# A change to a kernel

A Trainium2 kernel in raw Bass. Each change is traced through the code before it is run; then its result is given, and at the end why.

## The inputs

The reference program's inputs, by name, type and shape:

~~~text
x: float32 [4, 512, 512]
ctx_2048: float32 [4, 64, 512]
mask_BxSxS2_ff0: float32 [4, 512, 64]
g_xattn: float32 [2]
g_ffn: float32 [2]
L0_xattn_wq: float32 [512, 2048]
L0_xattn_wk: float32 [512, 512]
L0_xattn_wv: float32 [512, 512]
L0_xattn_wo: float32 [2048, 512]
L0_xattn_wk_ctx: float32 [512, 512]
L0_xattn_wv_ctx: float32 [512, 512]
L0_xattn_q_norm_w: float32 [128]
L0_xattn_k_norm_w: float32 [128]
L0_ffn_gate_w: float32 [16, 512]
L0_ffn_w_gate: float32 [16, 512, 352]
L0_ffn_w_up: float32 [16, 512, 352]
L0_ffn_w_down: float32 [16, 352, 512]
L0_ffn_sw_gate: float32 [512, 704]
L0_ffn_sw_up: float32 [512, 704]
L0_ffn_sw_down: float32 [704, 512]
L1_xattn_wq: float32 [512, 512]
L1_xattn_bq: float32 [512]
L1_xattn_wk: float32 [512, 512]
L1_xattn_bk: float32 [512]
L1_xattn_wv: float32 [512, 512]
L1_xattn_bv: float32 [512]
L1_xattn_wo: float32 [512, 512]
L1_xattn_bo: float32 [512]
L1_ffn_w1: float32 [2048, 512]
L1_ffn_g1: float32 [512]
L1_ffn_w2: float32 [2048, 512]
L1_ffn_g2: float32 [512]
L1_ffn_w3: float32 [512, 2048]
L1_ffn_g3: float32 [2048]
~~~

## The kernel

This version passes the check below. Parts that the changes do not touch are left out, as marked.

~~~python
from contextlib import ExitStack
import numpy as np
import concourse.bass as bass
from concourse import mybir
F32 = mybir.dt.float32
F32R = mybir.dt.float32r
BF16 = mybir.dt.bfloat16
F16 = mybir.dt.float16
I32 = mybir.dt.int32
ALU = mybir.AluOpType
ACT = mybir.ActivationFunctionType
AX = mybir.AxisListType
P = 128
B = 4
L = 512
D = 512
KD = D // P
NT = B * L // P
BT = L // P
T = 64
HD = 128
KVH = 4
GH = 4
KEYS = T + L
E = 16
TOPK = 4
I = 352
IS = 704
CAP = 256
EXPERT_TILES = -(-I // P)
H1 = 16
D1 = D // H1
F1 = 2048
# ... lines 34 to 36 left out
BIG = 1536.0
ROUND = 12582912.0 + 0x6600
def low_half(ap):
    return ap.bitcast(F16).rearrange("p (n two) -> p n two", two=2)[:, :, 0]
class Chain:
    def __init__(self, eng, sem):
        self.eng, self.sem, self.before, self.count = eng, sem, 0, 0
    def base(self, before):
        self.before, self.count = before, 0
    def link(self, ins):
        self.count += 1
        ins.then_inc(self.sem, 1)
    def order(self):
        self.eng.wait_ge(self.sem, self.before + self.count)
class Scope:
    def __init__(self, nc, ctx, stage):
        self.nc, self.ctx, self.stage, self.sems = nc, ctx, stage, []
        ctx.callback(self.clear)
    def clear(self):
        self.nc.clear_and_free_semaphores(self.sems)
        self.nc.all_engine_barrier()
    def sb(self, name, shape, dt=F32):
        return self.ctx.enter_context(self.nc.sbuf_tensor(f"{self.stage}_{name}", shape, dt))
    def ps(self, name, shape, dt=F32):
        return self.ctx.enter_context(self.nc.psum_tensor(f"{self.stage}_{name}", shape, dt))
    def sem(self, name):
        self.sems.append(self.nc.alloc_semaphore(f"{self.stage}_{name}"))
        return self.sems[-1]
# ... lines 65 to 70 left out
def attention0_stage(nc, x, ident, tri, gates, xT, x_in, ctx_in, wq_in, wk_in, wv_in, wo_in, wkc_in, wvc_in, qw_in, kw_in, g_xattn, g_ffn,
# ... lines 72 to 95 left out
    NH = GH + 1
# ... lines 97 to 159 left out
    def keys(t):
        return T + P * (t % BT + 1)
    def par(t):
        return t // BT % 2
    with ExitStack() as ctx:
        s_ = Scope(nc, ctx, "a0")
        raw = s_.sb("raw", [P, KD, 512])
        whi = s_.sb("whi", [P, 2, KD, 512], F32R)
        wlo = s_.sb("wlo", [P, 2, KD, 512], F32R)
# ... lines 169 to 171 left out
        sw = {n: s_.sb(f"sin_{n}", [P, BT, 2, HD // 2]) for n in "qk"}
# ... lines 173 to 185 left out
        sq = s_.sb("sq", [P, NH, HD])
# ... lines 187 to 192 left out
        ssc, msc, src = (s_.sb(n, [P, 2, KVH]) for n in ("ssc", "msc", "src"))
# ... lines 194 to 201 left out
        ctx_raw = qa[:].rearrange("p u h d -> p (u h d)")[:, 0:2 * D].rearrange("p (t d) -> p t d", t=2)
        wkv = pw[:].rearrange("p u n -> p (u n)").rearrange("p (k a n) -> p k a n", k=KD, a=2)
        even, odd = (pr[u][:].rearrange("p h n -> p (h n)") for u in range(2))
        ctxT = [home.rearrange("p (k n) -> p k n", k=KD) for home in (even[:, 0:D], tern[:].rearrange("p u n -> p (u n)").bitcast(F32))]
# ... lines 206 to 212 left out
        S = s_.ps("S", [P, 4, 512])
        TR = s_.ps("TR", [P, 2, 512])
        A = s_.ps("A", [P, 2, 512])
        ctx_loaded, tab_loaded, raw_loaded = s_.sem("ctx_loaded"), s_.sem("tab_loaded"), s_.sem("raw_loaded")
# ... lines 217 to 221 left out
        x_loaded = [s_.sem(f"x_loaded{b}") for b in range(B)]
# ... lines 223 to 241 left out
        SPLIT = KEYS // 2
# ... lines 243 to 628 left out
                        sem, count = {"P": (pT_ready, turn(before[2])), "T": (qT_ready, tile), "K": (kT_ready, tile),
                                      "Z": (ctx_copied, tile), "R": (xT_ready, tile), "H": (ck_copied, tile)}[before[0]]
# ... lines 631 to 745 left out
def ffn0_front_stage(nc, x, ident, tri, gates, gate_in, consts, sg_in, su_in, sd_in, ex_raw, ex_loaded, ex_weights,
                     xn_dram, y_dram, ids, slot_weight, xg, gathered):
    IT = [P] * 5 + [IS - 5 * P]
    AT = [sum(IT[:j]) for j in range(len(IT))]
    NI = len(IT)
    R0 = IT[0]
    NE = NT * E
    RING = 4
    NS = CAP // P
# ... lines 755 to 757 left out
    with ExitStack() as ctx:
        s = Scope(nc, ctx, "m")
        gh, gl, uh, ul = (ctx.enter_context(nc.sbuf_tensor(f"m_{q}", [P, KD, IS], F32R, side="right"))
                          for q in ("gh", "gl", "uh", "ul"))
        dh, dl = (s.sb(q, [R0, NI, D], F32R) for q in ("dh", "dl"))
        with ExitStack() as early:
            landing = early.enter_context(nc.sbuf_tensor("m_landing", [P, 2, NI * L], F32))
        midh, midl = (s.sb(q, [P, NI, L], F32R) for q in ("midh", "midl"))
        raw = [landing[:, z, 0:KD * IS].rearrange("p (k n) -> p k n", k=KD) for z in range(2)]
# ... lines 767 to 769 left out
        sil, mid = (s.sb(q, [P, 2, L]) for q in ("sil", "mid"))
# ... lines 771 to 780 left out
        lg, pm, mask, rank, valid, part, pos, eq, tmp, wgt = (s.sb(q, [P, NT, E]) for q in (
            "lg", "pm", "mask", "rank", "valid", "part", "pos", "eq", "tmp", "wgt"))
        half = lg
# ... lines 784 to 789 left out
        ones = s.sb("ones", [P, NE])
        red, inv = s.sb("red", [P, NT]), s.sb("inv", [P, NT])
# ... lines 792 to 800 left out
        DN = s.ps("DN", [P, 2, 512])
        LG = s.ps("LG", [P, 512])
        R = s.ps("R", [P, 512])
        w_loaded = [[s.sem(f"w_loaded{j}{k}") for k in range(KD)] for j in range(2)]
# ... lines 805 to 810 left out
        turned, copied, gw_turned, gw_ready, lg_ready = (s.sem(q) for q in ("turned", "copied", "gw_turned", "gw_ready", "lg_ready"))
        x_hi, x_lo, gu_full, silu_done, mid_done, mid_hi, mid_lo, dn_full, x_done = (s.sem(q) for q in (
            "x_hi", "x_lo", "gu_full", "silu_done", "mid_done", "mid_hi", "mid_lo", "dn_full", "x_done"))
# ... lines 814 to 854 left out
            def _(pool):
                pool.wait_ge(half_ready, 1)
                for i in range(NT):
                    pool.wait_ge(var_ready, i + 1)
                    pool.tensor_tensor(rstd[:, i % 2], veps[:, i % 2], mhalf[:], ALU.pow).then_inc(rstd_ready, 1)
                for r in range(RING):
                    pool.wait_ge(stored[r], 16 * NT // RING)
                pool.wait_ge(ids_ready, 1)
                for e in range(2):
                    for t in range(NS):
                        pool.indirect_dma_start(out=xg[:, e, t], out_offset=None, in_=xn_dram,
                                                in_offset=bass.IndirectOffsetOnAxis(ap=ids[:, NS * e + t:NS * e + t + 1], axis=0)).then_inc(gathered[e], 16)
# ... lines 867 to 1000 left out
                def step(ins):
                    c.link(ins)
                    c.order()
# ... lines 1004 to 1190 left out
    return (side[:, 0:gu].rearrange("p (k n) -> p k n", k=KD), side[:, gu:2 * gu].rearrange("p (k n) -> p k n", k=KD),
            side[:, 2 * gu:2 * gu + EXPERT_TILES * D].rearrange("p (k n) -> p k n", k=EXPERT_TILES))
def load_expert(sp, raw, loaded, e, wg_in, wu_in, wd_in):
    g, up, d = expert_parts(raw)
    for dst, src in ((g, wg_in), (up, wu_in)):
        sp.dma_start(dst, src[bass.ds(e, 1)].rearrange("o (k p) n -> p (o k) n", p=P)).then_inc(loaded, 16)
    wd = wd_in[bass.ds(e, 1)].rearrange("o i n -> (o i) n")
# ... lines 1198 to 1204 stand in the diff
    GU = KD * I
    FULL = 2 * GU + (NI - 1) * D
    TAIL = IT[-1][1]
# ... lines 1208 to 1225 stand in the diff
        dn_full, dn_copied = s.sem("dn_full"), s.sem("dn_copied")
        def pieces(j):
            if j < 2:
                return [(slice(0, P), slice(j * GU, (j + 1) * GU))]
            return [(slice(0, P), slice(2 * GU, FULL)), (slice(0, TAIL), slice(FULL, FULL + D))]
        with nc.Block() as block:
            @block.sync
            def _(sp):
                for e in range(2, E):
                    sp.wait_ge(gu_lo, 2 * (e - 1))
# ... lines 1236 to 1241 stand in the diff
                    return bass.IndirectOffsetOnAxis(ap=ids[:, NS * e + t:NS * e + t + 1], axis=0)
                def gather(e):
                    pool.wait_ge(x_turned, e - 1)
                    for t in range(NS):
                        pool.indirect_dma_start(out=xg[:, e % 2, t], out_offset=None, in_=xn_dram,
                                                in_offset=slots(e, t)).then_inc(gathered[e % 2], 16)
# ... lines 1248 to 1253 left out
                def add(e):
                    if e > 0:
                        pool.wait_ge(added, 16 * NS * e)
                    for t in range(NS):
                        pool.wait_ge(dn_copied, NS * e + t + 1)
                        pool.indirect_dma_start(out=y_dram, out_offset=slots(e, t), in_=eo[:, e % 2, t], in_offset=None,
                                                compute_op=ALU.add).then_inc(added, 16)
                split_lo(0)
                for e in range(E):
                    if e + 2 < E:
                        gather(e + 2)
                    if e + 1 < E:
# ... lines 1266 to 1271 stand in the diff
                def turn(e):
                    pe.wait_ge(gathered[e % 2], 16 * NS * (e // 2 + 1))
                    if e >= 1:
                        pe.wait_ge(x_lo, e)
                    for t in range(NS):
# ... lines 1277 to 1282 stand in the diff
                    gh, uh, dh = expert_parts(whi[u])
                    gl, ul, dl = expert_parts(wlo[u])
                    pe.wait_ge(x_lo, e + 1)
                    for t, (i0, rows) in enumerate(IT):
                        n = NI * e + t
                        if n >= 2:
                            pe.wait_ge(mid_done, n - 1)
                        for side, (wh, wl) in enumerate(((gh, gl), (uh, ul))):
                            if t == 0:
                                pe.wait_ge(gu_lo, 2 * e + side + 1)
                            for k in range(KD):
# ... lines 1294 to 1299 stand in the diff
                    for t in range(NS):
                        if e >= 1:
                            pe.wait_ge(dn_copied, NS * (e - 1) + t + 1)
                        for k, (i0, rows) in enumerate(IT):
                            if t == 0:
                                pe.wait_ge(mid_lo, NI * e + k + 1)
                            tok = slice(t * P, (t + 1) * P)
# ... lines 1307 to 1314 stand in the diff
                        if e >= 2:
                            act.wait_ge(dn_full, NS * (e - 1))
                    for q, cs in pieces(j):
                        last = act.activation(whi[e % 2][q, cs], raw[q, e % 2, cs], ACT.Copy)
                    last.then_inc(whi_ready, 1)
                def split_x(e):
# ... lines 1321 to 1333 left out
                for e in range(E):
                    for t, (i0, rows) in enumerate(IT):
                        n = NI * e + t
                        act.wait_ge(gu_full, n + 1)
                        if n >= 2:
                            act.wait_ge(mid_done, n - 1)
                        act.activation(sil[0:rows, n % 2], GUP[0:rows, n % 2, 0], ACT.Silu).then_inc(silu_done, 1)
                        act.wait_ge(mid_done, n + 1)
                        if t == 0 and e >= 2:
                            act.wait_ge(dn_full, NS * (e - 1))
# ... lines 1344 to 1352 stand in the diff
                    ve.wait_ge(x_hi, e + 1)
                    for t in range(NS):
                        tok = slice(t * P, (t + 1) * P)
                        last = ve.tensor_tensor(xgl[:, e % 2, :, tok], TR[:, t].rearrange("p (k t) -> p k t", k=KD),
                                                xgh[:, e % 2, :, tok].bitcast(F32), ALU.subtract)
                    last.then_inc(x_lo, 1)
                def split_down(e):
                    ve.wait_ge(whi_ready, NW * e + NW)
# ... lines 1361 to 1368 stand in the diff
                        ve.wait_ge(silu_done, n + 1)
                        ve.tensor_tensor(mid[0:rows, n % 2], GUP[0:rows, n % 2, 1], sil[0:rows, n % 2], ALU.mult).then_inc(mid_done, 1)
# ... lines 1371 to 1538 stand in the diff
    DVE_ORDER = "b0 D0 o0 M0 x0 Y0 N0 m0"
    POOL_ORDER = "B0 s0 p0 A0"
    AHEAD = {"PE": {"T": 2, "Q": 1, "K": 1, "S": 0, "P": -1, "V": -1, "U": -2, "Y": -2},
             "ACT": {"c": 3, "v": 3, "q": 2, "i": 1, "k": 1, "e": 0, "t": -1, "O": -1},
             "DVE": {"b": 3, "m": 3, "x": 2, "D": 0, "M": 0, "N": -1, "o": -2, "Y": -2},
             "POOL": {"B": 2, "p": 3, "s": 0, "A": -2}}
# ... lines 1545 to 1552 left out
    with ExitStack() as ctx:
        s_ = Scope(nc, ctx, "a1")
        ident_h = s_.sb("ident_h", [P, P], F16)
        half, mhalf, big = s_.sb("half", [P, 1]), s_.sb("mhalf", [P, 1]), s_.sb("big", [P, 1])
# ... lines 1557 to 1568 left out
        inv = s_.sb("inv", [P, H1 // 2, 2])
# ... lines 1570 to 1582 left out
        const_ready, dve = s_.sem("const_ready"), s_.sem("dve")
# ... lines 1584 to 1589 left out
        biased, x_done, turned = s_.sem("biased"), s_.sem("x_done"), s_.sem("turned")
        with nc.Block() as block:
            @block.sync
            def _(sp):
                prefetch(sp, turned)
            @block.gpsimd
            def _(pool):
                pool.wait_ge(const_ready, 6)
                def do(name, n, s):
                    u = s % 2
                    if name == "B":
                        pool.wait_ge(cx_ready, s + 1)
                        pool.tensor_tensor(x[:, s], x[:, s], gbo[:], ALU.add).then_inc(biased, 1)
                    if name == "p":
                        pool.wait_ge(var_ready, s + 1)
                        if s > 1:
                            pool.wait_ge(m_ready, 2 * (s - 1))
                        pool.tensor_tensor(root[:, u], var[:, u], half[:], ALU.pow).then_inc(root_ready, 1)
                        pool.tensor_tensor(unroot[:, u], var[:, u], mhalf[:], ALU.pow).then_inc(root_ready, 1)
                    if name == "s":
                        pool.wait_ge(max_ready, s + 1)
                        pool.tensor_tensor(p[:, u], p[:, u], pm[:, u].unsqueeze(2).broadcast_to([P, H1, T]), ALU.subtract).then_inc(centred, 1)
                    if name == "A":
                        pool.wait_ge(y_ready, s + 1)
                        pool.wait_ge(biased, s + 1)
                        pool.tensor_tensor(x[:, s], x[:, s], y[:, u], ALU.add).then_inc(x_done, 1)
                walk("POOL", POOL_ORDER, do)
# ... lines 1617 to 1665 left out
                def link(ins):
                    c.link(ins)
                    c.order()
# ... lines 1669 to 1825 left out
        ident_h = s_.sb("ident_h", [P, P], F16)
        big = s_.sb("big", [P, 1])
        half, mhalf, vbias, sbias = s_.sb("half", [P, 1]), s_.sb("mhalf", [P, 1]), s_.sb("vbias", [P, 1]), s_.sb("sbias", [P, 1])
# ... lines 1829 to 1850 left out
        const_ready, dve = s_.sem("const_ready"), s_.sem("dve")
# ... lines 1852 to 1872 left out
            def _(sp):
                out_rows = out.rearrange("b t d -> (b t) d")
                for s in range(NT):
                    sp.wait_ge(x_done, s + 1)
                    sp.dma_start(out_rows[s * P:(s + 1) * P, :], x[:, s]).then_inc(stored, 16)
                sp.wait_ge(stored, 16 * NT)
            @block.gpsimd
            def _(pool):
                pool.wait_ge(const_ready, 10)
                def do(name, n, s):
                    u = s % 2
                    if name == "h":
                        pool.wait_ge(h_ready, NC * s + n + 1)
                        if s > 1:
                            pool.wait_ge(hq_ready, 2 * (s - 2) + n // 2 + 1)
                        pool.tensor_tensor(hg[:, u, part(n)], h[:, u, part(n)], g3[:, part(n)], ALU.mult).then_inc(hg_ready, 1)
                    if name == "y":
                        pool.wait_ge(cx_ready, s + 1)
                        if s > 1:
                            pool.wait_ge(xq_ready, 2 * (s - 2) + n + 1)
                        pool.tensor_tensor(y[:, u, n], cx[:, u], g12[:, n], ALU.mult).then_inc(y_ready, 1)
                    if name == "t":
                        pool.wait_ge(ss_ready, s + 1)
                        pool.tensor_tensor(rooth[:, u], ssum[:, u], half[:], ALU.pow).then_inc(rooth_ready, 1)
                        pool.tensor_tensor(unrooth[:, u], ssum[:, u], mhalf[:], ALU.pow).then_inc(rooth_ready, 1)
                    if name == "p":
                        pool.wait_ge(var_ready, s + 1)
                        pool.tensor_tensor(root[:, u], var4[:, u], half[:], ALU.pow).then_inc(root_ready, 1)
                        pool.tensor_tensor(unroot[:, u], var4[:, u], mhalf[:], ALU.pow).then_inc(root_ready, 1)
                walk(POOL_ORDER, do)
# ... lines 1903 to 1949 left out
                def link(ins):
                    c.link(ins)
                    c.order()
# ... lines 1953 to 1980 left out
                        ve.tensor_scalar(xqT[:, u].rearrange("p k t -> p (k t)"), TB[:, TB_USE["T", s, 0] % 2], BIG, None,
                                         ALU.subtract).then_inc(xq_copied, 1)
# ... lines 1983 to 2048 left out
def build(nc, a, consts, out):
    with ExitStack() as ctx:
        def sb(scope, name, shape, dt=F32):
            return scope.enter_context(nc.sbuf_tensor(name, shape, dt))
        x = sb(ctx, "x_res", [P, NT, D])
        ident = sb(ctx, "ident_f32", [P, P])
        tri = sb(ctx, "tri_f32", [P, P])
        gates = sb(ctx, "gates", [P, 4])
        mean, at = sb(ctx, "mean", [P, 3]), sb(ctx, "at", [P, 3])
        tern_dram = [nc.dram_tensor(f"tern{j}", shape, BF16).ap() for j, shape in enumerate(((F1, D), (F1, D), (D, F1)))]
# ... lines 2059 to 2067 left out
        xn_dram = nc.dram_tensor("xn_rows", (NT * P + CAP, D), F32).ap()
        y_dram = nc.dram_tensor("y_rows", (NT * P + CAP, D), F32).ap()
        bridge, kept = ctx.enter_context(ExitStack()), ctx.enter_context(ExitStack())
        added = ctx.enter_context(nc.semaphore("expert_added"))
        att_loaded = [ctx.enter_context(nc.semaphore(f"att_loaded{j}")) for j in range(6)]
        x_loaded = [ctx.enter_context(nc.semaphore(f"x_loaded{b}")) for b in range(B)]
        with ExitStack() as layer:
            RAW, OUT = [P, 2, 2 * KD * I + EXPERT_TILES * D], [P, 2, CAP // P, D]
            with nc.sbuf_tensor("expert_out", OUT, F32, side="right") as eo, nc.sbuf_tensor("expert_raw", RAW, F32, side="right") as raw:
                pass
            ids = sb(kept, "ids", [P, E * CAP // P], I32)
            slot_weight = sb(kept, "slot_weight", [P, E * CAP // P])
            xg = sb(kept, "xg", [P, 2, CAP // P, D])
            shared = Scope(nc, layer, "ex")
            loaded = [shared.sem(f"loaded{u}") for u in range(2)]
            gathered = [shared.sem(f"gathered{u}") for u in range(2)]
            weights = (a["L0_ffn_w_gate"], a["L0_ffn_w_up"], a["L0_ffn_w_down"])
            ffn0_front_stage(nc, x, ident, tri, gates, a["L0_ffn_gate_w"], consts, a["L0_ffn_sw_gate"], a["L0_ffn_sw_up"],
                             a["L0_ffn_sw_down"], raw, loaded, weights, xn_dram, y_dram, ids, slot_weight, xg, gathered)
            ctx_raw, bv, gbo = sb(kept, "ctx_raw", [P, 2, D]), sb(kept, "bv", [P, D]), sb(kept, "gbo", [P, D])
            bq, bk = sb(kept, "bq", [P, KD]), sb(kept, "bk", [P, KD])
            def load_attention1(sp):
                sp.dma_start(ctx_raw[:], a["ctx_2048"].rearrange("b t d -> (b t) d").rearrange("(t p) d -> p t d", p=P)).then_inc(att_loaded[4], 16)
                for j, w in enumerate(("wk", "wv", "wq", "wo")):
                    sp.dma_start(x[:, j * KD:(j + 1) * KD], a[f"L1_xattn_{w}"].rearrange("(o p) c -> p o c", p=P)).then_inc(att_loaded[j], 16)
                with nc.allow_non_contiguous_dma(reason="one bias column per partition"):
                    sp.dma_start(bk[:], a["L1_xattn_bk"].rearrange("(o p) -> p o", p=P)).then_inc(att_loaded[5], 16)
# ... lines 2095 to 2126 stand in the diff
    inv = (1.0 / np.float32(10000.0) ** (np.arange(0, HD, 2, dtype=np.float32) / np.float32(HD))).astype(np.float32)
    ang = np.outer(np.arange(L, dtype=np.float32), inv).astype(np.float32)
    ang = np.concatenate([ang, ang], -1)
    sign = np.where(np.arange(HD) < HD // 2, -1.0, 1.0).astype(np.float32)
    q = np.arange(P)
    NS = CAP // P
    parts = np.zeros((P, NT, 5))
# ... lines 2134 to 2165 left out
~~~

## The check

Each version is built for the chip and then run in the instruction-level simulator with its race detector on. The run must end, and the outputs must be finite and agree with the reference within bounds. A version can fail by a data race, a semaphore race, a deadlock, NaN or inf, wrong values, a read of memory that it has not written, or a refusal by the build. The simulator fills memory that was never written with NaN and refuses most reads of bytes that still belong to an earlier tile.

## Change 1, to the kernel above

~~~diff
--- before.py
+++ after.py
@@ -1198,7 +1198,8 @@
     full = (EXPERT_TILES - 1) * P
     sp.dma_start(d[:, 0:EXPERT_TILES - 1], wd[0:full].rearrange("(k p) n -> p k n", p=P)).then_inc(loaded, 16)
     sp.dma_start(d[0:I - full, EXPERT_TILES - 1], wd[full:I]).then_inc(loaded, 16)
-def experts_stage(nc, ident, xn_dram, y_dram, wg_in, wu_in, wd_in, raw, loaded, ids, slot_weight, xg, gathered, eo, added, load_next):
+def experts_stage(nc, ident, xn_dram, y_dram, wg_in, wu_in, wd_in, raw, loaded, ids, slot_weight, xg, gathered, eo, added, load_next,
+                  homes, attention, x, mean, at, gates, mask_in, att_loaded, x_loaded):
     IT = [(0, 128), (128, 128), (256, 96)]
     NI = len(IT)
     NS = CAP // P
@@ -1208,18 +1209,31 @@
     NW = 3
     with ExitStack() as ctx:
         s = Scope(nc, ctx, "e")
-        whi = [s.sb(f"whi{u}", [P, 2 * GU + NI * D], F32R) for u in range(2)]
-        wlo = [s.sb(f"wlo{u}", [P, 2 * GU + NI * D], F32R) for u in range(2)]
-        xgh = s.sb("xgh", [P, 2, KD, CAP], F32R)
-        xgl = s.sb("xgl", [P, 2, KD, CAP], F32R)
-        sil = s.sb("sil", [P, 2, CAP])
-        midh = s.sb("midh", [P, 2, NI, CAP], F32R)
-        midl = s.sb("midl", [P, 2, NI, CAP], F32R)
-        TR = s.ps("TR", [P, NS, 512])
-        GUP = s.ps("GUP", [P, 2, 2, CAP])
-        DN = s.ps("DN", [P, NS, 512])
-        MID = s.ps("MID", [P, 2, 512])
+        whi, wlo, xgh, xgl, sil, midh, midl = homes["sbuf"]
+        TR, GUP, MID, DN = homes["psum"]
         mid = MID[:, :, 0:CAP]
+        wT, sq, gsw, mask, kbd, vbd, ctx_raw, bk, bv, bq, gbo, amax, sw, inv, ident_h, scalars = attention
+        att_turns = s.ps("att_turns", [P, 2, 512])
+        M = s.ps("M", [P, 2, 512])
+        TRB = s.ps("TRB", [P, 2, 1024], F16)
+        w_raw = x[:].rearrange("p (j o) d -> p j o d", j=4)
+        kvT = raw[:, 0, 0:2 * KD * D].rearrange("p (w k n) -> p w k n", w=2, k=KD)
+        ones, nbig = raw[:, 0, 2 * KD * D:2 * KD * D + P], raw[:, 0, 2 * KD * D + P:2 * KD * D + P + 1]
+        wi = raw[:, 1, 0:2 * KD * D].rearrange("p (w o n) -> p w o n", w=2, o=KD)
+        ctxT = xg[:, 0].rearrange("p t d -> p (t d)").rearrange("p (k n) -> p k n", k=KD)
+        vs = xg[:, 1]
+        diag = ctx_raw[:, 0].rearrange("p (o n) -> p o n", o=KD)
+        one_m, ratio, lu, um, lnu = (scalars[:, j] for j in range(5))
+        SCALE = float(np.float32(1.0 / np.sqrt(D1)))
+        TURNS = [(ctx_raw[:, t], ctxT[:, :, t * P:(t + 1) * P]) for t in range(2)]
+        TURNS += [(w_raw[:, w, o], kvT[:, w, :, o * P:(o + 1) * P]) for w in range(2) for o in range(KD)]
+        ACT_TURNS, DVE_TURNS = (0, 1, 2, 3, 6, 8), (4, 5, 7, 9)
+        *w_loaded, ctx_loaded, bias_loaded = att_loaded
+        const_ready, ones_ready, quant_ready, diag_ready = s.sem("const_ready"), s.sem("ones_ready"), s.sem("quant_ready"), s.sem("diag_ready")
+        tr_full, tr_act, tr_dve, trb_full, trb_act, trb_dve = (s.sem(q) for q in (
+            "tr_full", "tr_act", "tr_dve", "trb_full", "trb_act", "trb_dve"))
+        m_full, m_act, m_dve, mask_loaded, lu_ready, ln_ready, dve = (s.sem(q) for q in (
+            "m_full", "m_act", "m_dve", "mask_loaded", "lu_ready", "ln_ready", "dve"))
         whi_ready, gu_lo, down_lo = s.sem("whi_ready"), s.sem("gu_lo"), s.sem("down_lo")
         x_turned, x_hi, x_lo = s.sem("x_turned"), s.sem("x_hi"), s.sem("x_lo")
         gu_full, silu_done, mid_done, mid_hi, mid_lo = (s.sem(q) for q in ("gu_full", "silu_done", "mid_done", "mid_hi", "mid_lo"))
@@ -1236,6 +1250,15 @@
                     sp.wait_ge(down_lo, e - 1)
                     load_expert(sp, raw[:, e % 2], loaded[e % 2], e, wg_in, wu_in, wd_in)
                 load_next(sp)
+                sp.wait_ge(dn_full, NS * E)
+                sp.dma_start(mask[:], mask_in.rearrange("b t k -> (b t) k").rearrange("(s p) k -> p s k", p=P)).then_inc(mask_loaded, 16)
+                sp.wait_ge(tr_full, len(TURNS))
+                sp.wait_ge(quant_ready, 2 * KD)
+                sp.wait_ge(added, 16 * NS * E)
+                for b in range(B):
+                    sp.dma_start(x[:, b * BT:(b + 1) * BT, :],
+                                 y_dram[b * L:(b + 1) * L].rearrange("(t p) d -> p t d", p=P)).then_inc(x_loaded[b], 16)
+                sp.wait_ge(mask_loaded, 16)
             @block.gpsimd
             def _(pool):
                 def slots(e, t):
@@ -1266,6 +1289,12 @@
                         split_lo(e + 1)
                     if e >= 1:
                         add(e - 1)
+                pool.wait_ge(dn_full, NS * (E - 1))
+                pool.memset(kbd[:].rearrange("p g b n -> p (g b n)"), 0.0).then_inc(const_ready, 1)
+                pool.memset(vbd[:].rearrange("p b j n -> p (b j n)"), 0.0).then_inc(const_ready, 1)
+                pool.wait_ge(const_ready, 2)
+                for side in range(2):
+                    pool.memset(vbd[side * T:(side + 1) * T, :, :, 2 * D1 + side], 1.0).then_inc(const_ready, 1)
                 add(E - 1)
             @block.tensor
             def _(pe):
@@ -1277,6 +1306,47 @@
                         for k in range(KD):
                             last = pe.transpose(TR[:, t, k * P:(k + 1) * P], xg[:, e % 2, t, k * P:(k + 1) * P], ident[:])
                     last.then_inc(x_turned, 1)
+                def wait_copy(n):
+                    if n in ACT_TURNS:
+                        pe.wait_ge(tr_act, ACT_TURNS.index(n) + 1)
+                    else:
+                        pe.wait_ge(tr_dve, DVE_TURNS.index(n) + 1)
+                def att_turn(n):
+                    if n == 0:
+                        pe.wait_ge(ctx_loaded, 16)
+                    if n in (2, 2 + KD):
+                        pe.wait_ge(w_loaded[n // (2 + KD)], 16)
+                    if n >= 2:
+                        wait_copy(n - 2)
+                    for k in range(KD):
+                        last = pe.transpose(att_turns[:, n % 2, k * P:(k + 1) * P], TURNS[n][0][:, k * P:(k + 1) * P], ident[:])
+                    last.then_inc(tr_full, 1)
+                def keys(o):
+                    if o == 0:
+                        for n in (3, 5):
+                            wait_copy(n)
+                        pe.wait_ge(mid_done, NI * E)
+                    if o >= 2:
+                        pe.wait_ge((m_dve, m_act)[o % 2], 1)
+                    for k in range(KD):
+                        last = pe.matmul(M[:, o % 2, 0:B * T], kvT[:, 0, k, o * P:(o + 1) * P], ctxT[:, k], start=k == 0, stop=k == KD - 1)
+                    last.then_inc(m_full, 1)
+                def values(t):
+                    if t == 0:
+                        for n in (8, 9):
+                            wait_copy(n)
+                    pe.wait_ge((m_dve, m_act)[t], 2)
+                    for k in range(KD):
+                        last = pe.matmul(M[:, t], ctxT[:, k, t * P:(t + 1) * P], kvT[:, 1, k], start=k == 0, stop=k == KD - 1)
+                    last.then_inc(m_full, 1)
+                def quant_turn(n):
+                    w, o = n // KD, n % KD
+                    pe.wait_ge(quant_ready, n + 1)
+                    if n >= 2:
+                        pe.wait_ge((trb_act, trb_dve)[n % 2], n // 2)
+                    for k in range(KD):
+                        last = pe.transpose(TRB[:, n % 2, k * P:(k + 1) * P], low_half(wi[:, w, o, k * P:(k + 1) * P]), ident_h[:])
+                    last.then_inc(trb_full, 1)
                 turn(0)
                 for e in range(E):
                     u = e % 2
@@ -1294,6 +1364,9 @@
                                 last = mm3(pe, GUP[0:rows, n % 2, side], wh[:, k, i0:i0 + rows], wl[:, k, i0:i0 + rows],
                                            xgh[:, u, k], xgl[:, u, k], k == 0, k == KD - 1)
                         last.then_inc(gu_full, 1)
+                        if e == E - 1:
+                            att_turn(2 * t)
+                            att_turn(2 * t + 1)
                     if e + 1 < E:
                         turn(e + 1)
                     pe.wait_ge(down_lo, e + 1)
@@ -1307,8 +1380,45 @@
                             last = mm3(pe, DN[:, t], midh[0:rows, u, k, tok], midl[0:rows, u, k, tok], dh[0:rows, k], dl[0:rows, k],
                                        k == 0, k == NI - 1)
                         last.then_inc(dn_full, 1)
+                att_turn(6)
+                att_turn(7)
+                keys(0)
+                keys(1)
+                att_turn(8)
+                att_turn(9)
+                keys(2)
+                keys(3)
+                for n in range(KD):
+                    quant_turn(n)
+                values(0)
+                values(1)
+                pe.wait_ge(diag_ready, 1)
+                pe.wait_ge(ones_ready, 1)
+                pe.wait_ge(m_dve, 3)
+                for o in range(KD):
+                    last = pe.matmul(M[:, 0, o * P:(o + 1) * P], ones, diag[:, o], start=True, stop=True)
+                last.then_inc(m_full, 1)
+                for n in range(KD, 2 * KD):
+                    quant_turn(n)
             @block.scalar
             def _(act):
+                def copy_turn(n):
+                    act.wait_ge(tr_full, n + 1)
+                    act.activation(TURNS[n][1], att_turns[:, n % 2].rearrange("p (k t) -> p k t", k=KD), ACT.Copy).then_inc(tr_act, 1)
+                def keys(o):
+                    act.wait_ge(m_full, o + 1)
+                    if o == 1:
+                        act.wait_ge(const_ready, 4)
+                        act.wait_ge(bias_loaded, 64)
+                    for h in range(4):
+                        q = slice(D1 * h, D1 * (h + 1))
+                        last = act.activation(kbd[q, o, :, h * T:(h + 1) * T], M[q, 1, 0:B * T].rearrange("p (b t) -> p b t", b=B),
+                                              ACT.Identity, bias=bk[q, o:o + 1])
+                    last.then_inc(m_act, 1)
+                def copy_weight(n):
+                    act.wait_ge(trb_full, n + 1)
+                    act.activation(wT[n // KD][:, :, n % KD * P:(n % KD + 1) * P], TRB[:, n % 2, 0:D].rearrange("p (k t) -> p k t", k=KD),
+                                   ACT.Identity, bias=nbig).then_inc(trb_act, 1)
                 def split_hi(e, j):
                     if j == 0:
                         act.wait_ge(loaded[e % 2], 64 * (e // 2 + 1))
@@ -1344,9 +1454,21 @@
                         act.activation(midh[0:rows, e % 2, t], mid[0:rows, n % 2], ACT.Copy).then_inc(mid_hi, 1)
                         if e + 1 < E:
                             split_hi(e + 1, t)
+                        elif t < 2:
+                            copy_turn(2 * t)
+                            copy_turn(2 * t + 1)
                     if e + 1 < E:
                         split_x(e + 1)
                     scale(e)
+                copy_turn(6)
+                keys(1)
+                copy_turn(8)
+                keys(3)
+                act.wait_ge(ones_ready, 2)
+                for n in range(0, 2 * KD, 2):
+                    copy_weight(n)
+                act.wait_ge(lu_ready, 1)
+                act.activation(lnu, lu, ACT.Ln).then_inc(ln_ready, 1)
             @block.vector
             def _(ve):
                 def split_x(e):
@@ -1361,8 +1483,45 @@
                     for q, cs in pieces(2):
                         last = ve.tensor_tensor(wlo[e % 2][q, cs], raw[q, e % 2, cs], whi[e % 2][q, cs].bitcast(F32), ALU.subtract)
                     last.then_inc(down_lo, 1)
+                c = Chain(ve, dve)
+                def step(ins):
+                    c.link(ins)
+                    c.order()
+                def copy_turn(n):
+                    ve.wait_ge(tr_full, n + 1)
+                    ve.tensor_copy(TURNS[n][1], att_turns[:, n % 2].rearrange("p (k t) -> p k t", k=KD)).then_inc(tr_dve, 1)
+                def sizes(w):
+                    ve.wait_ge(w_loaded[2 + w], 16)
+                    for o in range(KD):
+                        c.link(ve.tensor_reduce(amax[:, w, o:o + 1], w_raw[:, 2 + w, o], AX.X, ALU.max, apply_absolute_value=True))
+                def quantise(w):
+                    for o in range(KD):
+                        ve.tensor_scalar(wi[:, w, o], w_raw[:, 2 + w, o], inv[:, w, o:o + 1], ROUND, ALU.mult, ALU.add).then_inc(quant_ready, 1)
+                def keys(o):
+                    ve.wait_ge(m_full, o + 1)
+                    if o == 0:
+                        ve.wait_ge(const_ready, 4)
+                        ve.wait_ge(bias_loaded, 64)
+                    for h in range(4):
+                        q = slice(D1 * h, D1 * (h + 1))
+                        last = ve.tensor_scalar(kbd[q, o, :, h * T:(h + 1) * T], M[q, 0, 0:B * T].rearrange("p (b t) -> p b t", b=B),
+                                                bk[q, o:o + 1], None, ALU.add)
+                    last.then_inc(m_dve, 1)
+                def values(t):
+                    ve.wait_ge(m_full, KD + t + 1)
+                    ve.tensor_tensor(vs[:, t], M[:, t], bv[:], ALU.add).then_inc(m_dve, 1)
+                    ve.wait_ge(m_dve, 3 + t)
+                    for half in range(2):
+                        src = vs[half * T:(half + 1) * T, t].rearrange("p (j s d) -> p j s d", s=2, d=D1)
+                        for side in range(2):
+                            c.link(ve.tensor_copy(vbd[side * T:(side + 1) * T, 2 * t + half, :, side * D1:(side + 1) * D1], src[:, :, side]))
+                def copy_weight(n):
+                    ve.wait_ge(trb_full, n + 1)
+                    ve.tensor_scalar(wT[n // KD][:, :, n % KD * P:(n % KD + 1) * P], TRB[:, n % 2, 0:D].rearrange("p (k t) -> p k t", k=KD),
+                                     BIG, None, ALU.subtract).then_inc(trb_dve, 1)
                 split_x(0)
                 split_down(0)
+                c.link(ve.tensor_copy(ident_h[:], ident[:]))
                 for e in range(E):
                     for t, (i0, rows) in enumerate(IT):
                         n = NI * e + t
@@ -1371,168 +1530,50 @@
                         ve.wait_ge(mid_hi, n + 1)
                         ve.tensor_tensor(midl[0:rows, e % 2, t], mid[0:rows, n % 2], midh[0:rows, e % 2, t].bitcast(F32),
                                          ALU.subtract).then_inc(mid_lo, 1)
+                        if (e, t) == (E - 1, 0):
+                            sizes(0)
                     if e + 1 < E:
                         split_x(e + 1)
                         split_down(e + 1)
-def attention1_setup_stage(nc, ident, gates, ctx_raw, raw, bk, bv, bq, gbo, mask_in, wT, sq, gsw, mask, kbd, vbd, x, y_dram, added,
-                           att_loaded, x_loaded, mean, at):
-    SCALE = float(np.float32(1.0 / np.sqrt(D1)))
-    with ExitStack() as ctx:
-        s = Scope(nc, ctx, "b")
-        ctxT = s.sb("ctxT", [P, KD, B * T])
-        kvT = s.sb("kvT", [P, 2, KD, D])
-        amax = s.sb("amax", [P, 2, KD])
-        sw = s.sb("sw", [P, 2, KD])
-        inv = s.sb("inv", [P, 2, KD])
-        wi = raw[:, 2:4]
-        diag = s.sb("diag", [P, KD, P])
-        ones = s.sb("ones", [P, P])
-        nbig = s.sb("nbig", [P, 1])
-        ident_h = s.sb("ident_h", [P, P], F16)
-        vs = s.sb("vs", [P, 2, D])
-        TR = s.ps("TR", [P, 2, 512])
-        TRB = s.ps("TRB", [P, 2, 1024], F16)
-        M = s.ps("M", [P, 2, 512])
-        one_m, ratio, u, um, lnu = (s.sb(n, [P, 3]) for n in ("one_m", "ratio", "u", "um", "lnu"))
-        u_ready, ln_ready = s.sem("u_ready"), s.sem("ln_ready")
-        *loaded, ctx_loaded, bias_loaded = att_loaded
-        dve, const_ready, quant_ready, diag_ready = s.sem("dve"), s.sem("const_ready"), s.sem("quant_ready"), s.sem("diag_ready")
-        tr_full, tr_copied, trb_full, trb_copied = s.sem("tr_full"), s.sem("tr_copied"), s.sem("trb_full"), s.sem("trb_copied")
-        m_full, m_read = s.sem("m_full"), s.sem("m_read")
-        mask_loaded = s.sem("mask_loaded")
-        TURNS = [(ctx_raw[:, t], ctxT[:, :, t * P:(t + 1) * P]) for t in range(2)]
-        TURNS += [(raw[:, w, o], kvT[:, w, :, o * P:(o + 1) * P]) for w in range(2) for o in range(KD)]
-        with nc.Block() as block:
-            @block.sync
-            def _(sp):
-                sp.dma_start(mask[:], mask_in.rearrange("b t k -> (b t) k").rearrange("(s p) k -> p s k", p=P)).then_inc(mask_loaded, 16)
-                sp.wait_ge(added, 16 * E * CAP // P)
-                for b in range(B):
-                    if b == 0:
-                        sp.wait_ge(tr_full, len(TURNS))
-                    if b == 2:
-                        sp.wait_ge(trb_full, 2 * KD)
-                    sp.dma_start(x[:, b * BT:(b + 1) * BT, :],
-                                 y_dram[b * L:(b + 1) * L].rearrange("(t p) d -> p t d", p=P)).then_inc(x_loaded[b], 16)
-                sp.wait_ge(mask_loaded, 16)
-            @block.tensor
-            def _(pe):
-                pe.wait_ge(ctx_loaded, 16)
-                for r, (src, _) in enumerate(TURNS):
-                    if r in (2, 2 + KD):
-                        pe.wait_ge(loaded[r // (2 + KD)], 16)
-                    if r >= 2:
-                        pe.wait_ge(tr_copied, r - 1)
-                    for k in range(KD):
-                        last = pe.transpose(TR[:, r % 2, k * P:(k + 1) * P], src[:, k * P:(k + 1) * P], ident[:])
-                    last.then_inc(tr_full, 1)
-                pe.wait_ge(tr_copied, len(TURNS))
-                use = 0
-                for o in range(KD):
-                    if use >= 2:
-                        pe.wait_ge(m_read, use - 1)
-                    for k in range(KD):
-                        last = pe.matmul(M[:, use % 2, 0:B * T], kvT[:, 0, k, o * P:(o + 1) * P], ctxT[:, k], start=k == 0, stop=k == KD - 1)
-                    last.then_inc(m_full, 1)
-                    use += 1
-                for t in range(2):
-                    pe.wait_ge(m_read, use - 1)
-                    for k in range(KD):
-                        last = pe.matmul(M[:, use % 2], ctxT[:, k, t * P:(t + 1) * P], kvT[:, 1, k], start=k == 0, stop=k == KD - 1)
-                    last.then_inc(m_full, 1)
-                    use += 1
-                pe.wait_ge(diag_ready, 1)
-                pe.wait_ge(m_read, use - 1)
-                for o in range(KD):
-                    last = pe.matmul(M[:, use % 2, o * P:(o + 1) * P], ones[:], diag[:, o], start=True, stop=True)
-                last.then_inc(m_full, 1)
-                for w in range(2):
-                    for o in range(KD):
-                        r = w * KD + o
-                        pe.wait_ge(quant_ready, r + 1)
-                        if r >= 2:
-                            pe.wait_ge(trb_copied, r - 1)
-                        for k in range(KD):
-                            last = pe.transpose(TRB[:, r % 2, k * P:(k + 1) * P], low_half(wi[:, w, o, k * P:(k + 1) * P]), ident_h[:])
-                        last.then_inc(trb_full, 1)
-            @block.scalar
-            def _(act):
-                for r, (_, dst) in enumerate(TURNS):
-                    act.wait_ge(tr_full, r + 1)
-                    act.activation(dst, TR[:, r % 2].rearrange("p (k t) -> p k t", k=KD), ACT.Copy).then_inc(tr_copied, 1)
-                for r in range(2 * KD):
-                    w, o = r // KD, r % KD
-                    act.wait_ge(trb_full, r + 1)
-                    act.activation(wT[w][:, :, o * P:(o + 1) * P], TRB[:, r % 2, 0:D].rearrange("p (k t) -> p k t", k=KD),
-                                   ACT.Identity, bias=nbig[:]).then_inc(trb_copied, 1)
-                act.wait_ge(u_ready, 1)
-                act.activation(lnu[:], u[:], ACT.Ln).then_inc(ln_ready, 1)
-            @block.gpsimd
-            def _(pool):
-                pool.memset(kbd[:].rearrange("p g b n -> p (g b n)"), 0.0).then_inc(const_ready, 1)
-                pool.memset(vbd[:].rearrange("p b j n -> p (b j n)"), 0.0).then_inc(const_ready, 1)
-                pool.wait_ge(const_ready, 2)
-                for side in range(2):
-                    r = slice(side * T, (side + 1) * T)
-                    pool.memset(vbd[r, :, :, 2 * D1 + side], 1.0).then_inc(const_ready, 1)
-            @block.vector
-            def _(ve):
-                c = Chain(ve, dve)
-                def step(ins):
-                    c.link(ins)
-                    c.order()
-                c.link(ve.memset(ones[:], 1.0))
-                c.link(ve.memset(nbig[:], -BIG))
-                c.link(ve.tensor_copy(ident_h[:], ident[:]))
-                for w in range(2):
-                    ve.wait_ge(loaded[2 + w], 16)
-                    for o in range(KD):
-                        c.link(ve.tensor_reduce(amax[:, w, o:o + 1], raw[:, 2 + w, o], AX.X, ALU.max, apply_absolute_value=True))
+                copy_turn(4)
+                copy_turn(5)
+                sizes(1)
+                ve.memset(ones, 1.0).then_inc(ones_ready, 1)
+                ve.memset(nbig, -BIG).then_inc(ones_ready, 1)
                 c.order()
                 step(ve.tensor_scalar(sw[:], amax[:], 1.0 / 127.0, 1e-8, ALU.mult, ALU.max))
                 step(ve.reciprocal(inv[:], sw[:]))
+                copy_turn(7)
+                ve.wait_ge(gu_lo, 2 * E)
+                quantise(0)
+                keys(0)
+                copy_turn(9)
+                quantise(1)
+                keys(2)
                 for o in range(KD):
                     last = ve.tensor_scalar(diag[:, o], ident[:], sw[:, 1, o:o + 1], None, ALU.mult)
                 last.then_inc(diag_ready, 1)
-                ve.wait_ge(const_ready, 4)
-                ve.wait_ge(bias_loaded, 64)
+                copy_weight(1)
+                copy_weight(3)
                 c.link(ve.tensor_scalar(sq[:], sw[:, 0], SCALE, None, ALU.mult))
                 c.link(ve.tensor_scalar(bq[:], bq[:], SCALE, None, ALU.mult))
                 c.link(ve.tensor_scalar(gbo[:], gbo[:], gates[:, 2:3], None, ALU.mult))
-                use = 0
-                for o in range(KD):
-                    ve.wait_ge(m_full, use + 1)
-                    for h in range(4):
-                        r = slice(D1 * h, D1 * (h + 1))
-                        last = ve.tensor_scalar(kbd[r, o, :, h * T:(h + 1) * T], M[r, use % 2, 0:B * T].rearrange("p (b t) -> p b t", b=B),
-                                                bk[r, o:o + 1], None, ALU.add)
-                    last.then_inc(m_read, 1)
-                    use += 1
-                for t in range(2):
-                    ve.wait_ge(m_full, use + 1)
-                    ve.tensor_tensor(vs[:, t], M[:, use % 2], bv[:], ALU.add).then_inc(m_read, 1)
-                    use += 1
-                    ve.wait_ge(m_read, use)
-                    for half in range(2):
-                        src = vs[half * T:(half + 1) * T, t].rearrange("p (j s d) -> p j s d", s=2, d=D1)
-                        for side in range(2):
-                            c.link(ve.tensor_copy(vbd[side * T:(side + 1) * T, 2 * t + half, :, side * D1:(side + 1) * D1], src[:, :, side]))
-                ve.wait_ge(m_full, use + 1)
-                ve.tensor_scalar(gsw[:], M[:, use % 2], gates[:, 2:3], None, ALU.mult).then_inc(m_read, 1)
-                for w in range(2):
-                    for o in range(KD):
-                        ve.tensor_scalar(wi[:, w, o], raw[:, 2 + w, o], inv[:, w, o:o + 1], ROUND, ALU.mult, ALU.add).then_inc(quant_ready, 1)
-                        ve.wait_ge(quant_ready, w * KD + o + 1)
-                step(ve.tensor_scalar(one_m[:], mean[:], -1.0, 1.0, ALU.mult, ALU.add))
-                step(ve.reciprocal(ratio[:], one_m[:]))
-                step(ve.scalar_tensor_tensor(ratio[:], ratio[:], 2.0, mean[:], ALU.mult, ALU.mult))
-                ve.tensor_scalar(u[:], ratio[:], 1.0, 1.0 + 2.0 ** -23, ALU.add, ALU.max).then_inc(u_ready, 1)
-                ve.wait_ge(u_ready, 1)
-                step(ve.tensor_scalar(um[:], u[:], 1.0, None, ALU.subtract))
-                step(ve.reciprocal(um[:], um[:]))
-                step(ve.scalar_tensor_tensor(um[:], ratio[:], 0.5 / 127.0, um[:], ALU.mult, ALU.mult))
+                step(ve.tensor_scalar(one_m, mean[:], -1.0, 1.0, ALU.mult, ALU.add))
+                step(ve.reciprocal(ratio, one_m))
+                step(ve.scalar_tensor_tensor(ratio, ratio, 2.0, mean[:], ALU.mult, ALU.mult))
+                ve.tensor_scalar(lu, ratio, 1.0, 1.0 + 2.0 ** -23, ALU.add, ALU.max).then_inc(lu_ready, 1)
+                ve.wait_ge(lu_ready, 1)
+                step(ve.tensor_scalar(um, lu, 1.0, None, ALU.subtract))
+                step(ve.reciprocal(um, um))
+                step(ve.scalar_tensor_tensor(um, ratio, 0.5 / 127.0, um, ALU.mult, ALU.mult))
+                values(0)
+                values(1)
+                ve.wait_ge(m_full, KD + 3)
+                c.link(ve.tensor_scalar(gsw[:], M[:, 0], gates[:, 2:3], None, ALU.mult))
+                copy_weight(5)
+                copy_weight(7)
                 ve.wait_ge(ln_ready, 1)
-                step(ve.tensor_tensor(at[:], lnu[:], um[:], ALU.mult))
+                step(ve.tensor_tensor(at[:], lnu, um, ALU.mult))
 def attention1_stage(nc, x, x_loaded, ident, wT, sq, bq, gsw, gbo, mask, kbd, vbd, prefetch):
     PE_ORDER = "S0 U0 P0 Q0 P1 T0 Y0 V0 K0 V1"
     ACT_ORDER = "q0 t0 i0 t1 c0 v0 k0 e0 O0"
@@ -2095,32 +2136,42 @@
                     sp.dma_start(bq[:], a["L1_xattn_bq"].rearrange("(o p) -> p o", p=P)).then_inc(att_loaded[5], 16)
                 sp.dma_start(bv[:], a["L1_xattn_bv"].partition_broadcast(P)).then_inc(att_loaded[5], 16)
                 sp.dma_start(gbo[:], a["L1_xattn_bo"].partition_broadcast(P)).then_inc(att_loaded[5], 16)
+            amax, sw, inv = (sb(kept, q, [P, 2, KD]) for q in ("w_amax", "w_scale", "w_inv"))
+            ident_h, scalars = sb(kept, "w_ident_h", [P, P], F16), sb(kept, "w_scalars", [P, 5, 3])
             bridge.enter_context(nc.sbuf_tensor("expert_out_kept", OUT, F32, side="right"))
-            layer.enter_context(nc.sbuf_tensor("expert_raw_kept", RAW, F32, side="right"))
-            experts_stage(nc, ident, xn_dram, y_dram, *weights, raw, loaded, ids, slot_weight, xg, gathered, eo, added, load_attention1)
+            bridge.enter_context(nc.sbuf_tensor("expert_raw_kept", RAW, F32, side="right"))
+            with ExitStack() as experts:
+                HALVES, TURNED, MIDDLE = [P, 2 * KD * I + EXPERT_TILES * D], [P, 2, KD, CAP], [P, 2, EXPERT_TILES, CAP]
+                pairs = [[sb(experts, f"e_w{half}{u}", HALVES, F32R) for half in ("hi", "lo")] for u in range(2)]
+                xgh, xgl = (sb(experts, f"e_xg{half}", TURNED, F32R) for half in "hl")
+                sil = sb(experts, "e_sil", [P, 2, CAP])
+                midh, midl = (sb(experts, f"e_mid{half}", MIDDLE, F32R) for half in "hl")
+                psum = [experts.enter_context(nc.psum_tensor(f"e_{q}", shape, F32)) for q, shape in (
+                    ("TR", [P, CAP // P, 512]), ("GUP", [P, 2, 2, CAP]), ("MID", [P, 2, 512]), ("DN", [P, CAP // P, 512]))]
+                homes = {"sbuf": ([p[0] for p in pairs], [p[1] for p in pairs], xgh, xgl, sil, midh, midl), "psum": psum}
+            att = kept.enter_context(ExitStack())
+            wT = [sb(att, f"wT{w}", [P, KD, D], BF16) for w in range(2)]
+            kbd = sb(att, "kbd", [P, KD, B, 4 * T])
+            vbd = sb(att, "vbd", [P, B, H1 // 2, 2 * D1 + 2])
+            sq, gsw = sb(att, "sq", [P, KD]), sb(att, "gsw", [P, D])
+            mask = sb(att, "mask", [P, NT, T])
+            attention = (wT, sq, gsw, mask, kbd, vbd, ctx_raw, bk, bv, bq, gbo, amax, sw, inv, ident_h, scalars)
+            experts_stage(nc, ident, xn_dram, y_dram, *weights, raw, loaded, ids, slot_weight, xg, gathered, eo, added, load_attention1,
+                          homes, attention, x, mean, at, gates, a["mask_BxSxS2_ff0"], att_loaded, x_loaded)
         with ExitStack() as weights:
-            with ExitStack() as att:
-                wT = [sb(att, f"wT{w}", [P, KD, D], BF16) for w in range(2)]
-                sq, gsw = sb(att, "sq", [P, KD]), sb(att, "gsw", [P, D])
-                mask = sb(att, "mask", [P, NT, T])
-                kbd = sb(att, "kbd", [P, KD, B, 4 * T])
-                vbd = sb(att, "vbd", [P, B, H1 // 2, 2 * D1 + 2])
-                raw = x[:].rearrange("p (j o) d -> p j o d", j=4)
-                attention1_setup_stage(nc, ident, gates, ctx_raw, raw, bk, bv, bq, gbo, a["mask_BxSxS2_ff0"], wT, sq, gsw, mask, kbd, vbd,
-                                       x, y_dram, added, att_loaded, x_loaded, mean, at)
-                bridge.close()
-                w12T = [weights.enter_context(nc.sbuf_tensor(f"w12T{j}", [P, KD, F1], BF16, side="right")) for j in range(2)]
-                w3T = weights.enter_context(nc.sbuf_tensor("w3T", [P, F1 // P, D], BF16, side="right"))
-                g12 = weights.enter_context(nc.sbuf_tensor("g12", [P, 2, D], F32, side="right"))
-                g3 = weights.enter_context(nc.sbuf_tensor("g3", [P, F1], F32, side="right"))
-                def turn_weights(sp, turned):
-                    for w, d in zip((*w12T, w3T), tern_dram):
-                        sp.dma_start_transpose(w[:], d).then_inc(turned, 16)
-                    sp.dma_start(g12[:, 0], a["L1_ffn_g1"].partition_broadcast(P)).then_inc(turned, 16)
-                    sp.dma_start(g12[:, 1], a["L1_ffn_g2"].partition_broadcast(P)).then_inc(turned, 16)
-                    sp.dma_start(g3[:], a["L1_ffn_g3"].partition_broadcast(P)).then_inc(turned, 16)
-                    sp.wait_ge(turned, 96)
-                attention1_stage(nc, x, x_loaded, ident, wT, sq, bq, gsw, gbo, mask, kbd, vbd, turn_weights)
+            bridge.close()
+            w12T = [weights.enter_context(nc.sbuf_tensor(f"w12T{j}", [P, KD, F1], BF16, side="right")) for j in range(2)]
+            w3T = weights.enter_context(nc.sbuf_tensor("w3T", [P, F1 // P, D], BF16, side="right"))
+            g12 = weights.enter_context(nc.sbuf_tensor("g12", [P, 2, D], F32, side="right"))
+            g3 = weights.enter_context(nc.sbuf_tensor("g3", [P, F1], F32, side="right"))
+            def turn_weights(sp, turned):
+                for w, d in zip((*w12T, w3T), tern_dram):
+                    sp.dma_start_transpose(w[:], d).then_inc(turned, 16)
+                sp.dma_start(g12[:, 0], a["L1_ffn_g1"].partition_broadcast(P)).then_inc(turned, 16)
+                sp.dma_start(g12[:, 1], a["L1_ffn_g2"].partition_broadcast(P)).then_inc(turned, 16)
+                sp.dma_start(g3[:], a["L1_ffn_g3"].partition_broadcast(P)).then_inc(turned, 16)
+                sp.wait_ge(turned, 96)
+            attention1_stage(nc, x, x_loaded, ident, wT, sq, bq, gsw, gbo, mask, kbd, vbd, turn_weights)
             kept.close()
             ffn1_stage(nc, x, ident, gates, g12, g3, w12T, w3T, at, out)
 def host_constants():
~~~

### Trace

1. Hunks in order.
   - Signature: `homes`, `attention`, `x`, `mean`, `at`, `gates`, mask input and load semaphores come in.
   - Body: expert buffers come from `homes`. New PSUM `att_turns`, `M`, `TRB`. Views `kvT`, `ones`, `nbig`, `wi` lie on `raw`, `ctxT` and `vs` on `xg`, `diag` on `ctx_raw`. About twenty new semaphores.
   - SP: mask load, then the reload of `x`.
   - Pool: `kbd`/`vbd` memsets before `add(E - 1)`.
   - PE, ACT, DVE: attention setup is woven into expert 15 and its tail; the old setup stage goes.
   - `build`: `raw` moves to `bridge`; expert buffers are allocated and freed in `experts`; `att` is allocated after them at the same place.

2. PSUM layout. `homes` takes TR (2 banks), GUP (2·2·256·4 = 4 KiB, 2 banks), MID (2), DN (2): all 8. They are freed before `att_turns`, `M`, `TRB` (2·1024·2 = 4 KiB) are taken, so with stack allocation `att_turns` lies on TR, `M` on GUP, `TRB` on MID. The unpacking `TR, GUP, MID, DN` matches the list order.

3. Does the SBUF overlay hit live weights? Pairs are hi0, lo0, hi1, lo1, each (2·1408 + 1536)·4 = 17408 B; hi0 and lo0 end at 34816. `wT` takes 0–8192, `kbd` to 24576, `vbd` to 33024, `sq` 16 B, `gsw` to about 35088, `mask` to about 39184. So `mask` and the tail of `gsw` lie in hi1, which expert 15 (u = 1) uses. The mask load waits `sp.wait_ge(dn_full, NS * E)` = 32, after every matmul of expert 15, and those follow the splits that read hi1. `gsw` is written after `m_full` 7. Closed.

4. Are the memsets early? `kbd` and `vbd` lie in hi0/lo0, last used by expert 14. `pool.wait_ge(dn_full, NS * (E - 1))` = 30 means expert 14's down matmuls are finished. The last fill of that pair is for e = 14, and `split_hi(e + 1, t)` is skipped at e = 15. Nobody touches the pair later. The two ones-memsets follow `const_ready` 2, and the consumers wait for 4.

5. `kvT` on raw[:, 0] (expert 14). First write: ACT `copy_turn(2)` at e = 15, t = 1, after `tr_full` 3. PE issued that after waiting `gu_lo` 30 (Pool's reads) and `down_lo` 15 (DVE's reads); ACT's own reads were signalled through `whi_ready`. `kvT` takes columns 0–4095, `ones` 4096–4223, `nbig` 4224, of 4352. They do not overlap.

6. `wi` on raw[:, 1] (expert 15). `ve.wait_ge(gu_lo, 2 * E)` closes Pool's reads; `split_down(15)` waited `whi_ready` 48, which covers ACT; DVE's own reads lie many instructions earlier, and `down_lo` 16 reached PE before `tr_full` 8, on which `copy_turn(7)` waited.

7. `ctxT` on xg[:, 0]: last read by `turn(14)` on PE, before `att_turn(0)`; ACT writes after `tr_full` 1. `vs` on xg[:, 1]: `turn(15)` precedes `m_full` 5. `diag` on ctx_raw[:, 0]: `att_turn(0)` read it; DVE writes after `m_full` 3. The Trainium skill's TensorE page says matmuls start and complete in program order, so these counts cover the earlier transposes.

8. Bank reuse. `att_turn(0)` comes after `pe.wait_ge(x_lo, e + 1)` = 16, so TR has been read. `keys(0)` waits `mid_done` 48, so GUP has been read by Silu and by the product. `quant_turn(0)` comes after `mid_lo` 48 (k = 2 in the down loop), so both MID readers are done. The PSUM page of the Trainium skill makes two engines on one bank and quadrant a collision, so the new readers need checking too: `M` bank 0 is read by DVE and bank 1 by ACT for keys; `TRB` even is ACT's, odd DVE's. Each bank has one reader at a time and PE waits on that reader.

9. Turn counts. PE order is 0,1 | 2,3 | 4,5 | 6,7 | 8,9. `wait_copy(n - 2)`: n = 2 needs `tr_act` 1, n = 5 needs `tr_act` 4, n = 6 needs `tr_dve` 1, n = 8 needs `tr_act` 5, n = 9 needs `tr_dve` 3. ACT copies 0,1,2,3,6,8 and DVE 4,5,7,9, so the indices agree. For `keys(0)`, waits on 3 and 5 give `tr_act` 4 and `tr_dve` 2: `ctxT` and all four `kvT` blocks of wk.

10. Can expert 15 hang? ACT at t = 0 stops at `tr_full` 2; PE reaches it after `gu_full` 46 with only `ctx_loaded` outstanding, which SP issues after load 15. PE at t = 1 needs `mid_done` 45, already reachable, then `w_loaded[0]` and copies 0, 1. At t = 2 it needs `mid_done` 46 and copies 2, 3. DVE's `sizes(0)` waits only for a load. No cycle.

11. Tail. PE `keys(2)` needs `m_dve` 1 and `keys(3)` `m_act` 1. ACT's `keys(1)` needs `const_ready` 4, which Pool gives before `add(15)`. `quant_turn(2)` needs `trb_act` 1, `quant_turn(3)` `trb_dve` 1; DVE reaches `copy_weight(1)` after `keys(2)`. `values(0)` needs `m_dve` 2, `values(1)` `m_act` 2. The diagonal product needs `m_dve` 3, given by DVE's `values(0)`, which waits only for `m_full` 5. `quant_turn(7)` needs `trb_dve` 3: `copy_weight(5)`, after `m_full` 7, which PE raised earlier. ACT's Ln needs `lu_ready`, raised before `values`. All ends.

12. DVE read-after-write. The VectorE page of the Trainium skill warns that the drain does not make it safe. `amax` to `sw` to `inv`: links 1 + 4 + 4 = 9, then `c.order()`, then `step`. `diag` reads ordered `sw`; `vs` is read after `m_dve` 3 + t; the `lu` chain waits at each link; `bq` and `gbo` follow `bias_loaded` 64. `ident_h` is link 1, ordered before any `quant_ready`. `ones` gives `ones_ready` 1 and `nbig` 2, from one engine in order.

13. Reload of `x`: `tr_full` 10 covers the wk/wv reads, `quant_ready` 8 the wq/wo reads (the reductions come earlier in DVE's ordered chain), `added` 16·2·16 = 512 all scatter-adds. The old stage's `loaded`, `tr_copied` and `m_read` waits all have replacements.

14. Values. ACT adds `nbig` = −1536 and DVE subtracts 1536: the same result. ACT's Identity with bias `bk` equals DVE's add, per 32-partition slice. Legal: Pool touches SBUF only, and 2-byte PSUM is read, not written, by ACT and DVE.

15. Space and lifetimes. The expert phase adds up to about 194 KiB against 208; kept growth is about 0.4 KiB. `bridge.close()` frees `raw` after the stage's block. Using handles after their scope closed also occurs with `landing` and `raw`. `scale` and attention1's own buffers are left out.

16. Nothing stands open. The riskiest access is the mask load into expert 15's hi1, closed by `sp.wait_ge(dn_full, NS * E)`; next the Pool memsets, closed by `dn_full` 30. The forecast is a pass, with the residue in unseen lines.

Verdict before the run: it passes the check (chance of passing: 83 in 100).

### Result

The version passed the check. It also gave the right result on a Trainium2 chip.

## Why change 1 passed

A near version failed with a data race:

~~~text
RaceCondition: Single-core race (core 0)
READ(bk) without proper synchronization with prior op WRITE(bk) that updates att_loaded5 to 16, but this READ only waited on att_loaded5 >= 0 since its last clear or decrement (16 increments before that are not counted). The prior op is SDMA packets on HWDGE queue of SP (qSPDynamicHW) engines 0,1,2,3,4,5,6,7,8,9,10,11,12,13,14,15 (#336 on engine 0).
Prior Instruction I-14676 :  SP DMACopy out=[dt.float32@bk_set:[[4, 128], [1, 4], [1, 1]]] in=[dt.float32@in_L1_xattn_bk_dram_set:[[1, 128], [128, 4], [1, 1]]] queue=qSPDynamicHW mode=Copy oob_is_err=True cce_op=AluOpType.bypass single_packet=False ant_dge_precooked=True  update:S[att_loaded5]+=16
[cut]
~~~

From that version to this one:

~~~diff
--- before.py
+++ after.py
@@ -1502,4 +1502,5 @@
                     if o == 0:
                         ve.wait_ge(const_ready, 4)
+                        ve.wait_ge(bias_loaded, 64)
                     for h in range(4):
                         q = slice(D1 * h, D1 * (h + 1))
@@ -1538,4 +1539,6 @@
                 copy_turn(5)
                 sizes(1)
+                ve.memset(ones, 1.0).then_inc(ones_ready, 1)
+                ve.memset(nbig, -BIG).then_inc(ones_ready, 1)
                 c.order()
                 step(ve.tensor_scalar(sw[:], amax[:], 1.0 / 127.0, 1e-8, ALU.mult, ALU.max))
@@ -1548,12 +1551,9 @@
                 quantise(1)
                 keys(2)
-                copy_weight(1)
-                copy_weight(3)
-                ve.memset(ones, 1.0).then_inc(ones_ready, 1)
-                ve.memset(nbig, -BIG).then_inc(ones_ready, 1)
                 for o in range(KD):
                     last = ve.tensor_scalar(diag[:, o], ident[:], sw[:, 1, o:o + 1], None, ALU.mult)
                 last.then_inc(diag_ready, 1)
-                ve.wait_ge(bias_loaded, 64)
+                copy_weight(1)
+                copy_weight(3)
                 c.link(ve.tensor_scalar(sq[:], sw[:, 0], SCALE, None, ALU.mult))
                 c.link(ve.tensor_scalar(bq[:], bq[:], SCALE, None, ALU.mult))
~~~

The easiest break is the DVE read of `bk`. In `keys(0)`, DVE adds `bk[q, o:o + 1]` to `M`, but `bk` arrives by a DMA that SP issues in `load_attention1`. The DVE line `ve.wait_ge(bias_loaded, 64)` under `if o == 0:` orders them: `bk`, `bq`, `bv` and `gbo` each add 16 to `att_loaded[5]`, so 64 means all four have landed. The Trainium skill's DMA page says the full increment is what shows the data landed. In-order DVE then covers `keys(2)` and the `bv` read in `values`. ACT's `keys(1)` has its own wait.

In the near version that wait stood after `keys(0)` and `keys(2)`. The message says `READ(bk)` waited only on `att_loaded5 >= 0`. The printed part does not name the reader. ACT's `keys(1)` had its wait in that version too, since the diff does not touch it, so the unguarded reader is DVE, first in `keys(0)`.

A second fault stood there, by the code and not run: DVE's `copy_weight(3)` needs `trb_full` 4. PE's `quant_turn(2)` needs `trb_act` 1. ACT's first `copy_weight` needs `ones_ready` 2, whose memsets came after `copy_weight(3)` on DVE. That is a cycle. Here the memsets follow `sizes(1)`, before any `copy_weight`, so ACT is released.

The chip run agreed as well.

The trace in hindsight. Steps 10 to 12 carry the pass, but not by the decisive line. Step 12 credits "`bq` and `gbo` follow `bias_loaded` 64" and never examines the DVE read of `bk` in `keys(0)`. Step 11 says "All ends" without listing ACT's waits on `ones_ready` 2 and `bias_loaded` 64; both are met, so the conclusion holds. Step 15 is false in "about 194 KiB": the printed buffers add to 194276 bytes, about 190 KiB, with left-out lines uncounted. The PSUM and SBUF overlay of steps 2 and 3 assumed stack placement; the pass fits it but does not print addresses. The other counts checked (48, 32, 30, 512, 9, 34816) hold.

To carry over. When a setup stage is woven into another stage's tail, recheck for each engine that a DMA-loaded operand is waited on before that engine's first read, and that a constant another engine waits for is written before any wait that depends on what that engine does behind its own wait for the constant.
